# A change to a kernel

A Trainium2 kernel in Tile for eight cores. Each change is traced through the code before it is run; then its result is given, and at the end why.

## The inputs

The reference program's inputs, by name, type and shape, before any split over the cores:

~~~text
x: bfloat16 [4, 64, 64, 256]
L0_conv_in_w: bfloat16 [256, 256]
L0_conv_in_b: bfloat16 [256]
L0_conv_out_w: bfloat16 [256, 256]
L0_conv_out_b: bfloat16 [256]
L0_conv_off_w: bfloat16 [256, 144]
L0_conv_off_b: bfloat16 [144]
L0_conv_mask_w: bfloat16 [256, 72]
L0_conv_mask_b: bfloat16 [72]
L0_conv_dw_k: bfloat16 [256, 1, 3, 3]
L0_conv_bn_g: bfloat16 [256]
L0_conv_bn_b: bfloat16 [256]
L0_conv_bn_m: bfloat16 [256]
L0_conv_bn_v: bfloat16 [256]
L1_attn_Wt: bfloat16 [256, 32]
L1_attn_Wx: bfloat16 [32, 256]
L1_attn_bh: bfloat16 [32]
L1_attn_Wa: bfloat16 [32, 1]
L1_attn_ba: bfloat16 [1]
L1_ffn_attention_mask: bfloat16 [8, 1, 1, 4096]
L1_ffn_wr: bfloat16 [256, 1]
L1_ffn_br: bfloat16 [1]
L1_ffn_w1: bfloat16 [256, 1024]
L1_ffn_b1: bfloat16 [1024]
L1_ffn_w2: bfloat16 [1024, 256]
L1_ffn_b2: bfloat16 [256]
~~~

## The kernel

This version passes the check below. Parts that the changes do not touch are left out, as marked.

~~~python
from contextlib import ExitStack
import numpy as np
import ml_dtypes
from concourse import bass, mybir
from concourse.kernels.custom_comms.operand import DstId, remote_transfer
from concourse.kernels.custom_comms.subchip_allgather import plan as plan_pairs
from concourse.libnrt import PhysicalAddress, get_dma_mask_from_physical, logical_to_physical_core_id
F32 = mybir.dt.float32
BF = mybir.dt.bfloat16
AF = mybir.ActivationFunctionType
ALU = mybir.AluOpType
AX = mybir.AxisListType
PSUM = bass.MemoryType.PSUM
# ... lines 14 to 27 left out
def plan(squares, nch=8, yb=10, qb=4, ab=8, pb=8):
# ... lines 29 to 41 left out
    while True:
# ... lines 43 to 63 left out
        if f < nch * 8:
            eng, d = fsteps[f % 8]
# ... lines 66 to 98 left out
        for k, eng, d in (("T", "DVE", 0.6), ("A", "ACT", 0.947), ("P", "POOL", 2.15)):
            s = sq["D" if k == "T" else k]
            if h[k] < len(s):
                p = s[h[k]]
                c.append((eng, E("M", 2 * p + 1) if k == "T" else E("RS", 2 * p + 1), 0 if k != "A" else 2, d, (k, p)))
        if h["AP"] < nch * ndu:
            j = h["AP"]
            if j // ndu < nch - 1:
                c.append(("POOL", E("X", j), 1, 2.15, ("AP", j)))
            else:
                c.append(("DVE", E("X", j), 0, 1.14, ("AP", j)))
        c = [(round(max(free[e], r), 3), pr, e, d, t) for e, r, pr, d, t in c if r < inf]
        if not c:
            break
        st, _, eng, d, t = min(c)
        k, i = t
        if k in ("X", "GE") and not exp_set:
            exp_set = True
            st += 1.283
        free[eng] = st + d
        fin = end[t] = st + d + lat
        out.append((st, t))
# ... lines 121 to 138 left out
        if (k == "X" and i % ndu == ndu - 1) or (k == "GE" and i == 15):
# ... lines 140 to 143 left out
def kernel(tc, ins, outs):
# ... lines 145 to 147 left out
    V = nc.vector
# ... lines 149 to 180 left out
    with tc.tile_pool(name="const", bufs=1) as cp:
        ident = cp.tile([128, 128], BF, name="ident")
        identf = cp.tile([128, 128], F32, name="identf")
        edge_t = cp.tile([128, 8], F32, name="edge_t")
        row0 = cp.tile([128, 128], BF, name="row0")
        ones_f = cp.tile([128, 128], F32, name="ones_f")
        eps5 = cp.tile([128, 1], F32, name="eps5")
        t_sb = cp.tile([128, 16, 256], F32, name="t_sb")
        V.memset(row0[:], 0.0)
        V.memset(row0[0:1, :], 1.0)
        V.memset(ones_f[:], 1.0)
        V.memset(eps5[:], 1e-5)
        mid = cp.tile([128, 1], F32, name="mid")
        V.memset(mid[:], -MID)
        t_dram = nc.dram_tensor("t_save", [128, 16, 256], F32)
        f = attn_prepare(tc, ins, locals(), cp)
        conv_phase(tc, ins, locals(), f)
        attn_ffn(tc, ins, out, locals(), f)
def conv_phase(tc, ins, e, f):
    nc = tc.nc
    V = nc.vector
    G = nc.gpsimd
    act = nc.scalar.activation
    mm = nc.tensor.matmul
    half, pid = e["half"], e["pid"]
    ident, identf, row0, edge_t, eps5, t_sb = (e[k] for k in ("ident", "identf", "row0", "edge_t", "eps5", "t_sb"))
    x = ins["x"]
    with ExitStack() as stack:
        pa = stack.enter_context(tc.tile_pool(name="pa", bufs=1))
        pw = stack.enter_context(tc.tile_pool(name="pw", bufs=1))
        pf = stack.enter_context(tc.tile_pool(name="pfar", bufs=2))
        inner = stack.enter_context(ExitStack())
        pi = inner.enter_context(tc.tile_pool(name="pi", bufs=1))
        xo = pa.tile([128, 16, 256], BF, name="xo")
        xt = pi.tile([128, 16, 256], BF, name="xt")
        for tt, base in ((xo, half * 32), (xt, 32 - half * 32)):
            for q in range(2):
                for h in range(2):
                    eng = nc.sync if h == 0 else nc.scalar
                    src = x[0, bass.ds(base + h * 16 + q * 8, 8), :, :].rearrange("y x c -> x y c")
                    eng.dma_start(tt[h * 64 : h * 64 + 64, q * 8 : q * 8 + 8, :], src)
# ... lines 222 to 225 left out
        shift = pa.tile([128, 5, 128], BF, name="shift")
# ... lines 227 to 229 left out
        for i, nm in enumerate(("v", "g", "m", "b")):
            G.dma_start(bnp[:, i, :], ins["L0_conv_bn_" + nm][:].rearrange("(k p) -> p k", p=128))
            if i == 0:
                G.dma_start(dwk[:], ins["L0_conv_dw_k"][:].rearrange("(k p) a h w -> p k (a h w)", p=128))
        G.dma_start(edge_t[:], e["d_edge"][bass.ds(pid, 1), :, :].rearrange("a p c -> (a p) c"))
        inw = pi.tile([128, 2, 256], BF, name="inw")
        G.dma_start(inw[:], ins["L0_conv_in_w"][:].rearrange("(k p) o -> p k o", p=128))
        inb = pi.tile([1, 256], BF, name="inb")
        G.dma_start(inb[:], ins["L0_conv_in_b"][:].unsqueeze(0))
        offw = pi.tile([128, 2, 144], BF, name="offw")
        G.dma_start(offw[:], ins["L0_conv_off_w"][:].rearrange("(k p) o -> p k o", p=128))
        mskw = pi.tile([128, 2, 72], BF, name="mskw")
        G.dma_start(mskw[:], ins["L0_conv_mask_w"][:].rearrange("(k p) o -> p k o", p=128))
        rows = pi.tile([1, 216], BF, name="rows")
        G.dma_start(rows[:, 0:144], ins["L0_conv_off_b"][:].unsqueeze(0))
        G.dma_start(rows[:, 144:216], ins["L0_conv_mask_b"][:].unsqueeze(0))
        outw = pa.tile([128, 2, 256], BF, name="outw")
        for kk in range(2):
            src = ins["L0_conv_out_w"][:].rearrange("(g c) o -> c g o", c=32)[kk * 16 : kk * 16 + 16]
            G.dma_start(outw[:, kk, :], src)
        outb = pa.tile([128, 256], BF, name="outb")
        G.memset(outb[:], 0.0)
        G.dma_start(outb[0:1, :], ins["L0_conv_out_b"][:].unsqueeze(0))
# ... lines 253 to 256 left out
        W = pa.tile([128, 5, 16, 5, 8], BF, name="W")
        Wsh = pa.tile([128, 5, 16, 5, 8], BF, name="Wsh")
        G.memset(W[:], 0.0)
        G.memset(Wsh[:], 0.0)
# ... lines 261 to 273 left out
        sc = pa.tile([128, 2, 2], F32, name="sc")
        with tc.tile_pool(name="ps0", bufs=1, space=PSUM) as ps0:
# ... lines 276 to 283 left out
            for ti, tt in enumerate((xo, xt)):
                for y in range(16):
                    for k in range(2):
                        last = ti == 1 and y == 15 and k == 1
                        ch = tt[:, y, k * 128 : k * 128 + 128]
                        mm(gram[:, k, :], ch, ch, start=first, stop=last, skip_group_check=True)
                        mm(sums[:, k : k + 1], ch, onec[:], start=first, stop=last, skip_group_check=True)
# ... lines 291 to 296 left out
            junk = pi.tile([128, 128], F32, name="junk")
            for k in range(2):
                V.tensor_copy(st[:, k, 0:1], sums[:, k : k + 1])
                V.scalar_tensor_tensor(junk[:], gram[:, k, :], 1.0, identf[:], ALU.mult, ALU.mult, accum_out=st[:, k, 1:2])
# ... lines 301 to 316 left out
            for yb in range(2):
                for h in range(2):
                    for k in range(2):
# ... lines 320 to 322 left out
                        else:
                            V.tensor_scalar(dst, tps[k][yb][:, :, h, :], sc[:, k, 0:1], sc[:, k, 1:2], ALU.mult, ALU.add)
                if yb == 0:
                    for k in range(2):
                        act(xnT[:, k, 0:2, 2:66], tqs[:, k, 0:2, 1, :], AF.Identity, bias=sct[:, 0, k, 1:2], scale=sct[:, 0, k, 0:1])
                        V.tensor_scalar(xnT[:, k, 34:36, 2:66], tqs[:, k, 2:4, 0, :], sct[:, 1, k, 0:1], sct[:, 1, k, 1:2], ALU.mult, ALU.add)
        with tc.tile_pool(name="pst", bufs=1, space=PSUM) as pst:
            f["setup"](pst, pi, pa)
        omw = pi.tile([128, 2, 3, 9, 8], BF, name="omw")
        omb = pi.tile([128, 3, 9, 8], BF, name="omb")
        inwp = pa.tile([128, 2, 32, 8], BF, name="inwp")
        inbp = pi.tile([128, 32, 8], BF, name="inbp")
        G.memset(inbp[:], 0.0)
        rowe = pi.tile([128, 2, 128], BF, name="rowe")
        for i in range(2):
            G.tensor_scalar(rowe[:, i], row0[:], edge_t[:, i : i + 1], None, ALU.mult)
        G.memset(omb[:], 0.0)
        for k in range(2):
            for xy in range(2):
                G.tensor_copy(omw[:, k, xy], offw[:, k].rearrange("p (g k t) -> p t k g", g=8, t=2)[:, xy])
            G.tensor_copy(omw[:, k, 2], mskw[:, k].rearrange("p (g k) -> p k g", g=8))
        for xy in range(2):
            G.tensor_copy(omb[0:1, xy], rows[:, 0:144].rearrange("p (g k t) -> p t k g", g=8, t=2)[:, xy])
        G.tensor_copy(omb[0:1, 2], rows[:, 144:216].rearrange("p (g k) -> p k g", g=8))
        for k in range(2):
            G.tensor_copy(inwp[:, k].rearrange("p c g -> p g c"), inw[:, k].rearrange("p (g c) -> p g c", g=8))
        G.tensor_copy(inbp[0:1].rearrange("p c g -> p g c"), inb[:].rearrange("p (g c) -> p g c", g=8))
        OM = pa.tile([128, 16, 3, 72], F32, name="OM")
        xp = pa.tile([128, 20, 32, 8], BF, name="xp")
        ps2 = inner.enter_context(tc.tile_pool(name="ps2", bufs=2, space=PSUM))
        if True:
            def dwconv(rc):
                for k in range(2):
                    cps = ps2.tile([128, 8, 64], F32, name="cps")
                    for t in range(9):
                        dy, dx = t // 3 - 1, t % 3 - 1
                        mm(cps[:], diag[:, k, t, :], xnT[:, k, rc * 8 + 2 + dy : rc * 8 + 10 + dy, 2 + dx : 66 + dx], start=t == 0, stop=t == 8)
                    y0 = (rc % 2) * 8
                    e["silu"] = act(x1T[:, k, y0 : y0 + 8, rc // 2, :], cps[:], AF.Silu, bias=bnb[:, k : k + 1])
            def offsets(yp):
                ops = ps2.tile([128, 2, 216], F32, name="ops")
                for yy in range(2):
                    y = yp * 2 + yy
# ... lines 366 to 368 left out
                act(OM[:, yp * 2 : yp * 2 + 2].rearrange("p y a b -> p y (a b)"), ops[:], AF.Copy)
            def project(rb):
                xpp = ps2.tile([128, 4, 256], F32, name="xpp")
# ... lines 372 to 381 left out
                act(xp[:, rb * 4 : rb * 4 + 4].rearrange("p r c g -> p (r c g)"), xpp[:].rearrange("p r c -> p (r c)"), AF.Copy)
            far2 = pa.tile([128, 2, 8, 72], F32, name="far2")
            tops = [pa.tile([128, 8], F32, name=f"top{i}") for i in range(2)]
            idxs = [pa.tile([128, 8], mybir.dt.uint32, name=f"idx{i}") for i in range(2)]
            more = pa.tile([128, 2], F32, name="more")
            found = [None, None]
            io64 = pa.tile([128, 64], F32, name="io64")
            G.iota(io64[:], [[1, 64]], base=0, channel_multiplier=0, allow_small_or_imprecise_dtypes=True)
            bias_b = pi.tile([128, 2, 128], BF, name="bias_b")
            brow = pa.tile([128, 256], BF, name="brow")
            brp = ps2.tile([128, 256], F32, name="cps")
            for k in range(2):
                V.tensor_scalar(bias_b[:, k], e["ones_f"][:], sc[:, k, 1:2], None, ALU.mult)
                mm(brp[:], bias_b[:, k], inwp[:, k].rearrange("p c g -> p (c g)"), start=k == 0, stop=False)
            mm(brp[:], row0[:], inbp[:].rearrange("p c g -> p (c g)"), start=False, stop=True)
            act(brow[:], brp[:], AF.Copy)
            def search(yh):
                flat = far2[:, yh].rearrange("p y j -> p (y j)")
                V.max(out=tops[yh][:], in_=flat)
                V.max_index(out=idxs[yh][:], in_max=tops[yh][:], in_values=flat)
            def locate(pool, yh):
                tab = pool.tile([128, 6], F32, name="tab")
                at = lambda a: bass.IndirectOffsetOnAxis(ap=a, axis=0)
                G.indirect_dma_start(tab[:], None, e["d_tab"][:], at(idxs[yh][:, 0:1]))
                oi = pool.tile([128, 1], mybir.dt.uint32, name="oi")
                V.tensor_scalar(oi[:], tab[:, 0:1], edge_t[:, 7:8], 1728.0 * yh, ALU.add, ALU.add)
                go = pool.tile([128, 145], F32, name="go")
                G.indirect_dma_start(go[:], None, e["om_d"][:], at(oi[:]))
                pos = pool.tile([128, 2], F32, name="pos")
                V.scalar_tensor_tensor(pos[:, 0:1], go[:, 0:1], edge_t[:, 4:5], tab[:, 1:2], ALU.add, ALU.add)
                V.scalar_tensor_tensor(pos[:, 1:2], go[:, 72:73], edge_t[:, 5 + yh : 6 + yh], tab[:, 2:3], ALU.add, ALU.add)
                c0 = pool.tile([128, 2], F32, name="c0")
                V.tensor_scalar(c0[:], pos[:], 0.0, 62.0, ALU.max, ALU.min)
                V.tensor_scalar(c0[:], c0[:], -0.5, ROUND, ALU.add, ALU.add)
                V.tensor_scalar(c0[:], c0[:], -ROUND, None, ALU.add)
                tok = pool.tile([128, 1], mybir.dt.uint32, name="tok")
                V.scalar_tensor_tensor(tok[:], c0[:, 1:2], 64.0, c0[:, 0:1], ALU.mult, ALU.add)
                xg = pool.tile([128, 2, 512], BF, name="xg")
                for j in range(2):
                    G.indirect_dma_start(xg[:, j, :], None, x[0].rearrange("r c d -> (r c) d"), at(tok[:]), element_offset=j * 64 * 256)
                dd = pool.tile([128, 2, 2], F32, name="dd")
                V.tensor_tensor(dd[:, :, 0], pos[:], c0[:], ALU.subtract)
                V.tensor_scalar(dd[:, :, 1], dd[:, :, 0], -1.0, None, ALU.add)
                V.scalar_tensor_tensor(dd[:], dd[:], -1.0, dd[:], ALU.mult, ALU.min)
                V.tensor_scalar(dd[:], dd[:], 1.0, 0.0, ALU.add, ALU.max)
                cw = pool.tile([128, 5], F32, name="cw")
                for j in range(2):
                    V.tensor_scalar(cw[:, j * 2 : j * 2 + 2], dd[:, 0, :], dd[:, 1, j : j + 1], None, ALU.mult)
                V.tensor_reduce(cw[:, 4:5], cw[:, 0:4], AX.X, ALU.add)
                mg = pool.tile([128, 1], F32, name="mg")
                V.scalar_tensor_tensor(mg[:], tops[yh][:, 0:1], 1.0, go[:, 144:145], ALU.is_ge, ALU.mult)
                dg = pool.tile([128, 5, 128], BF, name="dg")
                for i in range(5):
                    V.tensor_scalar(dg[:, i], ident[:], cw[:, i : i + 1], None, ALU.mult)
                return tab, xg, dg, mg
            def sample(ps, pool, loc):
                tab, xg, dg, mg = loc
                vt = ps.tile([128, 2, 128], F32, name="fp")
                for k in range(2):
                    for i in range(4):
                        o = i % 2 * 256 + k * 128
                        mm(vt[:, k], xg[:, i // 2, o : o + 128], dg[:, i], start=(k == 0 and i == 0), stop=i == 3, skip_group_check=True)
                nt = pool.tile([128, 2, 128], BF, name="nt")
                for k in range(2):
                    act(nt[:, k], vt[:, k], AF.Identity, scale=sc[:, k, 0:1])
                pr = ps.tile([128, 256], F32, name="kq")
                for k in range(2):
                    mm(pr[:], nt[:, k], inwp[:, k].rearrange("p c g -> p (c g)"), start=k == 0, stop=False)
                mm(pr[:], dg[:, 4], brow[:], start=False, stop=True)
                S = pool.tile([128, 32, 8], BF, name="S")
# ... lines 452 to 463 stand in the diff
                top = pool.tile([1, 1], F32, name="top")
                V.tensor_reduce(top[:], ct[:], AX.X, ALU.max)
                V.tensor_scalar(top[:], top[:], -1.0, None, ALU.add)
                ni = pool.tile([1, 1], mybir.dt.int32, name="ni")
                V.tensor_copy(ni[:], top[:])
                n = nc.values_load(ni[0:1, 0:1], min_val=0, max_val=576)
                with tc.For_i(0, n, 1):
                    for yh in range(2):
# ... lines 472 to 478 stand in the diff
                        tab, mg = loc[0], loc[3]
# ... lines 480 to 493 stand in the diff
                            row = xo[:, yh * 8 + y, :]
                            V.scalar_tensor_tensor(row, dl[:], hot[:, 1, y : y + 1], row, ALU.mult, ALU.add)
            def weights(yh):
                ys = slice(yh * 8, yh * 8 + 8)
                S3 = [128, 8, 72]
                o2, ml = OM[:, ys, 0:2, :], OM[:, ys, 2, :]
                mx = pw.tile([128, 8, 8], F32, name="mx")
                me = pw.tile(S3, F32, name="me")
                kg = lambda a: a.rearrange("p y (k g) -> p y g k", g=8)
                k9 = lambda a: a.rearrange("p y (k g) -> p y k g", g=8)
                bc = lambda a: a[:].unsqueeze(2).to_broadcast([128, 8, 9, 8])
                V.tensor_reduce(mx[:], kg(ml), AX.X, ALU.max)
                V.tensor_tensor(k9(me[:]), k9(ml), bc(mx), ALU.subtract)
                act(me[:], me[:], AF.Exp)
                hat = pw.tile([128, 3, 8, 2, 72], BF, name="hat")
                ab = pw.tile([128, 8, 2, 72], F32, name="ab")
                act(ab[:], o2, AF.Abs)
                act(hat[:, 0], o2, AF.Relu, scale=-1.0)
                act(hat[:, 2], o2, AF.Relu)
                act(hat[:, 1], ab[:], AF.Identity, scale=-1.0, bias=1.0)
                V.tensor_reduce(mx[:], kg(me[:]), AX.X, ALU.add)
                V.reciprocal(mx[:], mx[:])
                V.tensor_tensor(k9(me[:]), k9(me[:]), bc(mx), ALU.mult)
                far = far2[:, yh]
                V.tensor_tensor(far[:], ab[:, :, 0, :], ab[:, :, 1, :], ALU.max)
                mb = pw.tile(S3, BF, name="mb")
                V.scalar_tensor_tensor(mb[:], far[:], 1.0, me[:], ALU.is_lt, ALU.mult)
                A = pw.tile([128, 3, 8, 72], BF, name="A")
                for ey in range(3):
                    V.tensor_tensor(A[:, ey], mb[:], hat[:, ey, :, 1, :], ALU.mult)
                for ex in range(3):
                    p_ = pw.tile([128, 3, 8, 72], BF, name=f"p{ex}")
                    eng = G if ex == 2 and yh == 0 else V
                    eng.tensor_tensor(p_[:], A[:], hat[:, ex, :, 0, :].unsqueeze(1).to_broadcast([128, 3, 8, 72]), ALU.mult)
                    for ey in range(3):
                        wv = W[:, ex : ex + 3, ys, ey : ey + 3, :].rearrange("p a y b g -> p a y (b g)")
                        eng.tensor_tensor(wv, wv, p_[:, ey].rearrange("p y (a q) -> p a y q", a=3), ALU.add)
                omv = e["om_d"][:].rearrange("(p y j) o -> p y (j o)", p=128, y=16)[:, ys]
                nc.sync.dma_start(omv[:, :, 0:144], OM[:, ys, 0:2, :].rearrange("p y a b -> p y (a b)"))
                nc.sync.dma_start(omv[:, :, 144:216], me[:])
                search(yh)
                V.tensor_scalar(more[:, yh : yh + 1], tops[yh][:, 1:2], 1.0, None, ALU.is_ge)
                found[yh] = locate(pf, yh)
                for i, d in enumerate((1, 3, 0, 4)):
                    s = d - 2
                    for h in range(2):
                        a, n = h * 64 + max(0, s), 64 - abs(s)
                        eng = (nc.sync, nc.scalar)[h]
                        eng.dma_start(Wsh[a : a + n, d, ys], W[a - s : a - s + n, d, ys])
            for rc in (0, 2):
                dwconv(rc)
            for yp in range(4):
                offsets(yp)
            for rc in (1, 3):
                dwconv(rc)
            for yp in range(4, 8):
                offsets(yp)
# ... lines 551 to 583 stand in the diff
                def accumulate(d, tf):
                    for j in range(2):
                        mm(zps[j][:], shift[:, d, :], tf[:, j * 512 : j * 512 + 512], start=count[0] == 0, stop=count[0] == 25)
                    count[0] += 1
                taps = [(d, dy) for d in (2, 1, 3, 0, 4) for dy in range(5)]
                pool_taps = [(2, 3), (2, 4), (1, 3), (1, 4), (3, 4), (0, 4), (4, 4)]
                rest = [t for t in taps if t not in pool_taps]
                slow = None
                for i, t in enumerate(rest):
                    if i % 5 in (0, 2) and i < 17:
                        if slow is not None:
# ... lines 595 to 612 stand in the diff
                    if last and j == 1:
                        V.tensor_copy(dst, zps[j][:])
                    else:
                        act(dst, zps[j][:], AF.Copy)
                zt = ps4.tile([128, 4, 2, 128], BF, name="zps0" if last else "zt")
                for y in range(4):
                    for k in range(2):
                        nc.tensor.transpose(zt[:, y, k, :], zb[:, y, k * 128 : k * 128 + 128], ident[:])
                ztb = pz.tile([128, 4, 2, 128], BF, name="ztb")
                flat = lambda a: a.rearrange("p y k c -> p (y k c)")
                if last:
                    act(flat(ztb[:, 0:2]), flat(zt[:, 0:2]), AF.Copy)
                    V.tensor_copy(flat(ztb[:, 2:4]), flat(zt[:, 2:4]))
                else:
                    act(flat(ztb[:]), flat(zt[:]), AF.Copy)
                for yy in range(2):
                    ops2 = ps4.tile([128, 2, 256], F32, name="zps1" if last and yy else "ops2")
                    for y2 in range(2):
                        y = yy * 2 + y2
                        for k in range(2):
                            mm(ops2[:, y2, :], ztb[:, y, k, :], outw[:, k, :], start=(k == 0 and y2 == 0), stop=False, skip_group_check=True)
                        mm(ops2[:, y2, :], row0[:], outb[:], start=False, stop=False, skip_group_check=True)
                        mm(ops2[:, y2, :], ident[:], xo[:, yq * 4 + y, :], start=False, stop=True, skip_group_check=True)
                    ya = yq * 4 + yy * 2
                    act(t_sb[:, ya : ya + 2, :], ops2[:], AF.Copy)
                f["tokens"](ps4, pz, yq, "zt")
                f["features"](ps4, yq, ("kq", "fp", "zt", "ops2", "zps0", "zps1", "zps2", "zps3") if last else ("fp",))
def pair_send(tc, dst, src):
    with tc.collective(replica_groups=CORES, shared_outs=[dst], sems=2) as cc:
        passed = cc.remote_sem_update_broadcast(cc.sems[1]).ins
        for arm in tc.SwitchCoreId([mybir.EngineType.Pool], n=256):
            me = plan_pairs(2, arm.node_id_4 & 1)[arm.pa.phys]
            (w,) = [w for w in me.writes if w.dst != arm.pa.phys]
            pa = PhysicalAddress.from_phys(w.dst)
            cc.remote_dma_fused([remote_transfer(dst_ids=[DstId(rid=pa.rid, pnc=pa.pnc)], dma_engine_mask=w.engines, remote_sem=cc.sems[0].sem, src=src, dst=dst)])
        cc.wait_inc(cc.sems[0], 8, acquire=[dst])
        cc.wait_inc(cc.sems[1], passed.remote_sem_inc(), acquire=[dst])
def attn_prepare(tc, ins, e, po):
    nc = tc.nc
    V = nc.vector
    act = nc.scalar.activation
    mm = nc.tensor.matmul
    ident, eps5, t_sb, ones_f, mid, t_dram = (e[k] for k in ("ident", "eps5", "t_sb", "ones_f", "mid", "t_dram"))
# ... lines 656 to 666 left out
    def setup(ps, pool, keep):
        signs.append(keep.tile([128, 4, 128], BF, name="sgq"))
        for w in range(2):
            nc.sync.dma_start(signs[w][:].rearrange("p a b -> p (a b)"), e["d_sg"][:, w * 512 : w * 512 + 512])
        wt = pool.tile([128, 2, 32], BF, name="wt", bufs=1)
        nc.sync.dma_start(wt[:], ins["L1_attn_Wt"][:].rearrange("(k p) u -> p k u", p=128))
        wx = pool.tile([32, 256], BF, name="wx", bufs=1)
        nc.sync.dma_start(wx[:], ins["L1_attn_Wx"][:])
        bh = pool.tile([128, 1], BF, name="bh", bufs=1)
        V.memset(bh[:], 0.0)
        for i in (1, 3):
            nc.sync.dma_start(bh[i * 32 : i * 32 + 32, :], ins["L1_attn_bh"][:].unsqueeze(1))
        nc.sync.dma_start(wa[:], ins["L1_attn_Wa"][:])
        V.tensor_copy(bhf[:], bh[:])
        for i in range(2):
            V.tensor_copy(wkq[:, :, i * 64 + 32 : i * 64 + 64], wt[:])
            wxp = ps.tile([128, 32], BF, name="wxp")
# ... lines 684 to 686 left out
        wabs = pool.tile([32, 2], F32, name="wabs", bufs=1)
        V.tensor_scalar(wabs[:, 0:1], wa[:], -1.0, None, ALU.mult)
        V.tensor_tensor(wabs[:, 0:1], wabs[:, 0:1], wa[:], ALU.max)
        wps = ps.tile([32, 1], F32, name="cps")
        mm(wps[:], ones_f[0:32, 0:32], wabs[:, 0:1], start=True, stop=True)
# ... lines 692 to 695 left out
        was = pool.tile([32, 1], BF, name="was", bufs=1)
        V.tensor_scalar(was[:], wa[:], wabs[:, 1:2], None, ALU.mult)
        cps = ps.tile([128, 4], F32, name="cps")
        for g in range(4):
            mm(cps[:, g : g + 1], sgt[0:32, g, :], was[:], start=g == 0, stop=g == 3, skip_group_check=True)
        V.tensor_copy(coef[:], cps[:])
    def tokens(ps, pool, c, tag):
# ... lines 703 to 705 left out
        for i in range(4):
            V.bn_stats(st[:, i, :], t_sb[:, c * 4 + i, :])
# ... lines 708 to 714 left out
        for i in range(4):
            if hh == 1 and i % 2 == 1:
                V.tensor_scalar(kv[:, i, :], t_sb[:, c * 4 + i, :], rs[:, i : i + 1], nb[:, i : i + 1], ALU.mult, ALU.add)
            else:
                act(kv[:, i, :], t_sb[:, c * 4 + i, :], AF.Identity, bias=nb[:, i : i + 1], scale=rs[:, i : i + 1])
        tp = ps.tile([128, 2, 4, 128], BF, name=tag)
# ... lines 721 to 724 left out
        act(lnT[:].rearrange("p k t -> p (k t)"), tp[:].rearrange("p k y t -> p (k y t)"), AF.Copy)
        kq = ps.tile([128, 512], F32, name="kq")
# ... lines 727 to 731 left out
        V.tensor_scalar(hi, hi, UNIT_MAX, None, ALU.min, ALU.max, accum_out=KV[:, hh, m0 : m0 + 1])
        V.tensor_scalar(hi, hi, -UNIT_MAX, None, ALU.max, ALU.min, accum_out=KV[:, hh, m0 + 1 : m0 + 2])
        low = slice(64, 128)
        V.scalar_tensor_tensor(hi[low], kq[low], bhf[low], hi[low], ALU.add, ALU.subtract)
        V.tensor_scalar(hi[low], hi[low], LOW_MAX, -LOW_MAX, ALU.min, ALU.max)
        nc.sync.dma_start(t_dram[:, c * 4 : c * 4 + 4, :], t_sb[:, c * 4 : c * 4 + 4, :])
        if c % 2 == 1:
            pair_send(tc, KVP[:, hh, :], KV[:, hh, :])
    def features(ps, c, tags):
        n = 0
        for dst in (Fk0, Fq):
            w = int(dst is Fq)
            src = KV[:, c // 2, 2048 + (c % 2) * 512 : 2560 + (c % 2) * 512]
            for t in range(4):
                fp = ps.tile([128, 512], F32, name=tags[n % len(tags)])
                n += 1
                mm(fp[:], signs[w][:, t, :], src, start=True, stop=True)
                act(dst[:, t, c * 512 : c * 512 + 512], fp[:], AF.Exp, bias=mid[:])
    return dict(Fk0=Fk0, Fq=Fq, features=features, KV=KV, KVP=KVP, sgt=sgt, coef=coef, wkq=wkq, wsum=wsum, setup=setup, tokens=tokens)
def attn_ffn(tc, ins, out, e, f):
    nc = tc.nc
    V = nc.vector
    act = nc.scalar.activation
    mm = nc.tensor.matmul
    KV, KVP, sgt, coef, Fk0, Fq = (f[k] for k in ("KV", "KVP", "sgt", "coef", "Fk0", "Fq"))
    with tc.tile_pool(name="pb", bufs=1) as pb:
# ... lines 758 to 760 left out
        nc.sync.dma_start(wr[:], ins["L1_ffn_wr"][:].rearrange("(k p) o -> p (k o)", p=128))
        br = pb.tile([128, 1], BF, name="br")
        nc.sync.dma_start(br[:], ins["L1_ffn_br"][:].unsqueeze(0).to_broadcast([128, 1]))
# ... lines 764 to 766 left out
        nc.sync.dma_start(w1[:], ins["L1_ffn_w1"][:].rearrange("(k p) o -> p k o", p=128))
        w2 = pb.tile([128, 8, 256], BF, name="w2")
        nc.sync.dma_start(w2[:], ins["L1_ffn_w2"][:].rearrange("(k p) o -> p k o", p=128))
        woth = pb.tile([128, 16], F32, name="woth")
        b1 = pb.tile([128, 8], BF, name="b1")
        nc.sync.dma_start(b1[:], ins["L1_ffn_b1"][:].rearrange("(k p) -> p k", p=128))
# ... lines 773 to 776 left out
        nc.sync.dma_start(b2[0:1, :], ins["L1_ffn_b2"][:].unsqueeze(0))
        with tc.tile_pool(name="pc", bufs=1) as pc:
# ... lines 779 to 786 left out
        with tc.If(bad > 0):
            exact_attention(tc, ins, e, locals())
        ffn(tc, ins, out, e, locals())
def unsafe(tc, e, f, pool):
    nc = tc.nc
    V = nc.vector
    ends = pool.tile([128, 4], F32, name="ends")
    for i, kv in enumerate((f["KV"], f["KVP"])):
        V.tensor_reduce(ends[:, i * 2 : i * 2 + 1], kv[:, :, 3072:3076], AX.XY, ALU.max)
        V.tensor_reduce(ends[:, i * 2 + 1 : i * 2 + 2], kv[:, :, 3072:3076], AX.XY, ALU.min)
    flags = pool.tile([128, 4], F32, name="flags")
    for i in range(4):
        V.tensor_scalar(flags[:, i : i + 1], ends[:, i : i + 1], UNIT_MAX * (1, -1)[i % 2], None, (ALU.is_ge, ALU.is_le)[i % 2])
    V.tensor_scalar(ends[0:32, 0:1], f["wsum"][:], ALPHA_MAX, None, ALU.is_gt)
    V.tensor_tensor(flags[0:32, 0:1], flags[0:32, 0:1], ends[0:32, 0:1], ALU.add)
    total = pool.tile([1, 1], F32, name="total")
    badi = pool.tile([1, 1], mybir.dt.int32, name="badi")
    with tc.tile_pool(name="psu", bufs=1, space=PSUM) as psu:
        sm = psu.tile([1, 4], F32, name="sm")
        nc.tensor.matmul(sm[:], e["ones_f"][:, 0:1], flags[:], start=True, stop=True)
        V.tensor_reduce(total[:], sm[:], AX.X, ALU.add)
    V.tensor_copy(badi[:], total[:])
    return nc.values_load(badi[0:1, 0:1], min_val=0, max_val=1024)
def exact_attention(tc, ins, e, f):
    nc = tc.nc
    V = nc.vector
    act = nc.scalar.activation
    mm = nc.tensor.matmul
    ident, eps5, t_sb, t_dram = (e[k] for k in ("ident", "eps5", "t_sb", "t_dram"))
# ... lines 816 to 819 left out
    with (
        tc.tile_pool(name="xa", bufs=1) as xa,
        tc.tile_pool(name="xb", bufs=2) as xb,
        tc.tile_pool(name="psx", bufs=2, space=PSUM) as psx,
    ):
        bh = xa.tile([32, 1], BF, name="xbh")
        nc.sync.dma_start(bh[:], ins["L1_attn_bh"][:].unsqueeze(1))
# ... lines 827 to 829 left out
        nc.sync.dma_start(wab[:], ins["L1_attn_Wa"][:].rearrange("u o -> o u").to_broadcast([128, 32]))
# ... lines 831 to 833 left out
        for b in range(32):
# ... lines 835 to 843 left out
            V.tensor_scalar(ks[:], kp[:], bhx[:], None, ALU.add)
# ... lines 845 to 850 left out
        nc.sync.dma_start(t_sb[:], t_dram[:])
        for qt in range(16):
            al = xa.tile([128, 4096], F32, name="xal")
            for u in range(32):
# ... lines 855 to 859 left out
                else:
                    V.scalar_tensor_tensor(al[:], kb[:], waf[:, u : u + 1], al[:], ALU.mult, ALU.add)
            mx = xb.tile([128, 1], F32, name="xmx")
            V.tensor_reduce(mx[:], al[:], AX.X, ALU.max)
            V.tensor_scalar(mx[:], mx[:], -1.0, None, ALU.mult)
            pr = xa.tile([128, 4096], BF, name="xpr")
            act(pr[:], al[:], AF.Exp, bias=mx[:])
            sm = xb.tile([128, 1], F32, name="xsm")
            V.tensor_reduce(sm[:], pr[:], AX.X, ALU.add)
            V.reciprocal(sm[:], sm[:])
            av = psx.tile([128, 256], F32, name="xav")
            for b in range(32):
                tp = psx.tile([128, 128], BF, name="xt")
                nc.tensor.transpose(tp[:], pr[:, b * 128 : b * 128 + 128], ident[:])
                pt = xb.tile([128, 128], BF, name="xpt")
                V.tensor_copy(pt[:], tp[:])
                mm(av[:], pt[:], block(b), start=b == 0, stop=b == 31)
            V.scalar_tensor_tensor(t_sb[:, qt, :], av[:], sm[:], t_sb[:, qt, :], ALU.mult, ALU.add)
            st = xb.tile([128, 6], F32, name="xst")
            mv = xb.tile([128, 2], F32, name="xmv")
            V.bn_stats(st[:], t_sb[:, qt, :])
# ... lines 881 to 885 left out
            V.tensor_scalar(l2[:], t_sb[:, qt, :], mv[:, 0:1], rs[:], ALU.subtract, ALU.mult)
# ... lines 887 to 893 left out
            V.tensor_scalar(wsb[:, qt : qt + 1], wp[:], brf[:], None, ALU.add)
            V.tensor_tensor(t_sb[:, qt, :], t_sb[:, qt, :], l2[:], ALU.add)
def attention(tc, e, f):
    nc = tc.nc
    V = nc.vector
    act = nc.scalar.activation
    mm = nc.tensor.matmul
    G = nc.gpsimd
    ident, eps5, t_sb = (e[k] for k in ("ident", "eps5", "t_sb"))
    KV, KVP, Fq, FqN, Fk, sgt, lnT2, wsb, wr, brf = (f[k] for k in ("KV", "KVP", "Fq", "FqN", "Fk", "sgt", "lnT2", "wsb", "wr", "brf"))
    yb, qb, ab, pb = 10, 4, 8, 8
    order = plan(SQUARES, 8, yb, qb, ab, pb)[0]
    mode = lambda p: SQUARES[p % len(SQUARES)]
    dual = lambda p: p % 5 in (1, 2, 4)
    with (
        tc.tile_pool(name="py", bufs=yb) as py,
        tc.tile_pool(name="pq", bufs=qb) as pq,
        tc.tile_pool(name="pA", bufs=ab) as pA,
        tc.tile_pool(name="pP", bufs=pb) as pP,
        tc.tile_pool(name="pacc", bufs=1) as pacc,
        tc.tile_pool(name="pln", bufs=1) as pln,
        tc.tile_pool(name="psD", bufs=3, space=PSUM) as psD,
        tc.tile_pool(name="psN", bufs=3, space=PSUM) as psN,
        tc.tile_pool(name="psA", bufs=1, space=PSUM) as psA,
        tc.manual_schedule(engines={mybir.EngineType.PE, mybir.EngineType.Activation, mybir.EngineType.DVE, mybir.EngineType.Pool}),
    ):
# ... lines 920 to 941 left out
        def finish(c, s):
# ... lines 943 to 951 left out
            elif s == 1:
# ... lines 953 to 956 left out
                for q in range(2):
                    V.scalar_tensor_tensor(t_sb[:, c * 2 + q, :], T[("av", c)][:, q, :], rd[:, q : q + 1], t_sb[:, c * 2 + q, :], ALU.mult, ALU.add)
                for q in range(2):
                    V.bn_stats(st[:, q, :], t_sb[:, c * 2 + q, :])
# ... lines 961 to 965 left out
            elif s == 3:
# ... lines 967 to 969 left out
                V.scalar_tensor_tensor(nw[:], mv[:, :, 1], eps5[:], nw[:], ALU.add, ALU.mult)
                V.tensor_scalar(nw[:], nw[:], -0.5, 1.5, ALU.mult, ALU.add)
                V.tensor_tensor(rs[:], rs[:], nw[:], ALU.mult)
                l2 = T["l2"] = pln.tile([128, 2, 256], BF, name="l2")
                for q in range(2):
                    V.tensor_scalar(l2[:, q, :], t_sb[:, c * 2 + q, :], mv[:, q, 0:1], rs[:, q : q + 1], ALU.subtract, ALU.mult)
# ... lines 976 to 987 left out
            else:
                V.tensor_scalar(wsb[:, qs], T["wp"][:], brf[:], None, ALU.add)
                V.tensor_tensor(t_sb[:, qs, :], t_sb[:, qs, :], T["l2"][:], ALU.add)
        for k, i in order:
# ... lines 992 to 999 left out
            elif k == "A":
                act(T[("y", i)][:], T[("y", i)][:], AF.Square)
            elif k == "P":
                G.tensor_tensor(T[("y", i)][:], T[("y", i)][:], T[("y", i)][:], ALU.mult)
# ... lines 1004 to 1011 left out
            elif k == "EV":
                A = fetch("A", p, pA, [128, 2, 512], F32)
                act(A[:, i % 2, :], T.pop(("al", i))[:], AF.Copy)
            elif k == "X":
                P = fetch("P", i, pP, [128, 2, 512], BF)
                act(P[:], T.pop(("A", i))[:], AF.Exp)
# ... lines 1018 to 1023 left out
            elif k == "AP":
                acc = fetch("acc", i // 8, pacc, [128, 2, 512], F32)
                eng = G
                if i % 8 == 0:
                    eng.tensor_copy(acc[:], T[("P", i)][:])
                elif i % 8 < 7:
                    eng.tensor_tensor(acc[:], acc[:], T[("P", i)][:], ALU.add)
                else:
                    accb = T[("accb", i // 8)] = pacc.tile([128, 2, 512], BF, name="accb", bufs=1)
                    eng.tensor_tensor(accb[:], acc[:], T[("P", i)][:], ALU.add)
# ... lines 1034 to 1042 left out
            elif k == "GM":
                D = T[("G", i)] = psD.tile([128, 512], F32, name="D")
                c0 = 2048 + (i % 2) * 512
                mm(D[:], sgt[:, i // 4, :], KVP[:, i % 4 // 2, c0 : c0 + 512], start=True, stop=True)
            elif k == "GE":
                act(Fk[1][:, i // 4, (i % 4) * 512 : (i % 4) * 512 + 512], T.pop(("G", i))[:], AF.Exp, bias=e["mid"][:])
            elif k == "F":
                finish(i // 8, i % 8)
def rank0_routes(slot):
    phys = [logical_to_physical_core_id(i, slot, trn_type="TRN2") for i in range(128)]
    routes = {}
    for i, ps in enumerate(phys):
        dst = phys[i - i % 8]
        mask = get_dma_mask_from_physical(ps, dst)
        routes[ps] = i % 8, dst, sum(1 << b for b in [b for b in range(16) if mask >> b & 1][:8])
    return routes
def ffn(tc, ins, out, e, f):
    nc = tc.nc
    V = nc.vector
    act = nc.scalar.activation
    mm = nc.tensor.matmul
    t_sb, ones_f, row0, identf, pid = (e[k] for k in ("t_sb", "ones_f", "row0", "identf", "pid"))
    lnT2, wsb, b1f, b2, w1, w2, woth = (f[k] for k in ("lnT2", "wsb", "b1f", "b2", "w1", "w2", "woth"))
    J, ROUNDS = 15, 7
    with tc.tile_pool(name="pf", bufs=1) as pf, tc.tile_pool(name="pg", bufs=2) as pg, tc.tile_pool(name="ps6", bufs=2, space=PSUM) as ps6:
        pair_send(tc, woth[:], wsb[:])
        wall = pf.tile([128, 32], F32, name="wall")
        V.tensor_copy(wall[:, 0:16], wsb[:])
        V.tensor_copy(wall[:, 16:32], woth[:])
        jt = pf.tile([128, J], F32, name="jt")
        nc.gpsimd.iota(jt[:], [[1, J]], base=1, channel_multiplier=0, allow_small_or_imprecise_dtypes=True)
        mm2 = pf.tile([128, 2], F32, name="mm2")
        V.tensor_reduce(mm2[:, 0:1], wall[:], AX.X, ALU.max)
        V.tensor_reduce(mm2[:, 1:2], wall[:], AX.X, ALU.min)
# ... lines 1077 to 1079 left out
        ex = pf.tile([2, 1], F32, name="ex")
        V.tensor_reduce(ex[:], tr[:], AX.X, ALU.max)
        d2 = pf.tile([2, 2], F32, name="d2")
        V.tensor_scalar(d2[:], identf[0:2, 0:2], ex[:], None, ALU.mult)
        bb = ps6.tile([128, 2], F32, name="sp")
        mm(bb[:], ones_f[0:2, :], d2[:], start=True, stop=True)
        lo = pf.tile([128, 1], F32, name="lo")
        rng = pf.tile([128, 1], F32, name="rng")
        tmp1 = pf.tile([128, 2], F32, name="tmp1")
        V.tensor_copy(tmp1[:], bb[:])
        V.tensor_tensor(rng[:], tmp1[:, 0:1], tmp1[:, 1:2], ALU.add)
        V.tensor_scalar(lo[:], tmp1[:, 1:2], -1.0, None, ALU.mult)
        steps = pf.tile([128, ROUNDS, J], F32, name="steps")
        rngs = pf.tile([128, ROUNDS], F32, name="rngs")
# ... lines 1094 to 1096 left out
        for it in range(ROUNDS):
            thr = pg.tile([128, J], F32, name="thr")
            V.tensor_scalar(thr[:], steps[:, it, :], lo[:], None, ALU.add)
            cmp = pg.tile([128, J, 32], F32, name="cmp")
            V.tensor_tensor(cmp[:], wall[:].unsqueeze(1).to_broadcast([128, J, 32]), thr[:].unsqueeze(2).to_broadcast([128, J, 32]), ALU.is_gt)
            cnt = pg.tile([128, J], F32, name="cnt")
            V.tensor_reduce(cnt[:], cmp[:], AX.X, ALU.add)
            ct = ps6.tile([128, J], F32, name="sp")
            mm(ct[:], ones_f[:], cnt[:], start=True, stop=True)
            jj = pg.tile([128, J], F32, name="jj")
            js = pg.tile([128, 1], F32, name="js")
            V.tensor_scalar(jj[:], ct[:], 2046.5, None, ALU.is_gt, ALU.add, accum_out=js[:])
            V.scalar_tensor_tensor(lo[:], js[:], rngs[:, it : it + 1], lo[:], ALU.mult, ALU.add)
        sel = pf.tile([128, 16], F32, name="sel")
        V.tensor_scalar(sel[:], wsb[:], lo[:], None, ALU.is_gt)
        V.tensor_tensor(sel[:], sel[:], wsb[:], ALU.mult)
        routes = [rank0_routes(i) for i in range(2)]
        hT = pf.tile([128, 8, 2048], BF, name="hT")
        ob = pf.tile([128, 16, 256], BF, name="ob")
        for cp in range(2):
            for hc in range(8):
                hp = ps6.tile([128, 2, 512], F32, name="hp")
                for j in range(2):
                    c = cp * 2 + j
                    for k in range(2):
                        mm(hp[:, j, :], w1[:, k, hc * 128 : hc * 128 + 128], lnT2[:, k, c * 4 : c * 4 + 4, :].rearrange("p y t -> p (y t)"), start=k == 0, stop=k == 1)
                act(hT[:, hc, cp * 1024 : cp * 1024 + 1024], hp[:].rearrange("p j t -> p (j t)"), AF.Gelu_apprx_tanh, bias=b1f[:, hc : hc + 1])
            for y in range(cp * 8, cp * 8 + 8, 2):
                yp = ps6.tile([128, 2, 256], F32, name="yp")
                for j in range(2):
# ... lines 1127 to 1140 stand in the diff
                    rank, to, mask = routes[arm.node_id_4 & 1][arm.pa.phys]
                    if rank:
                        pa = PhysicalAddress.from_phys(to)
                        cc.remote_dma_fused([remote_transfer(dst_ids=[DstId(rid=pa.rid, pnc=pa.pnc)], dma_engine_mask=mask, remote_sem=cc.sems[c].sem, src=mine, dst=og[:, rank, :])])
                    else:
                        cc.wait_inc(cc.sems[c], 56, acquire=[og[:]])
                with tc.If(pid == 0):
                    for r in range(8):
                        src = ob[:, y0 : y0 + n, :] if r == 0 else og[:, r, :].rearrange("p (y c) -> p y c", y=n)
                        dst = out[r // 2].rearrange("(f h y) x c -> f h x y c", f=2, h=2)[r % 2, :, :, y0 : y0 + n, :]
                        for h in range(2):
                            eng = nc.scalar if c > 0 and h else nc.sync
                            eng.dma_start(dst[h], src[h * 64 : h * 64 + 64])
            cc.wait_inc(cc.sems[-1], passed.remote_sem_inc(), acquire=[og[:] for og in ogs])
~~~

## The check

Each version is built for the chip and then run in the instruction-level simulator with its race detector on. The run must end, and the outputs must be finite and agree with the reference within bounds. A version can fail by a data race, a semaphore race, a deadlock, NaN or inf, wrong values, a read of memory that it has not written, or a refusal by the build. The simulator fills memory that was never written with NaN and refuses most reads of bytes that still belong to an earlier tile. Tile gives a tile its slot at its first write; tiles of one tag take their slots in the order in which the code first writes them, while other ready work may be reordered; a deadlock over slots is found when the kernel is built.

## Change 1, to the kernel above

~~~diff
--- before.py
+++ after.py
@@ -452,12 +452,12 @@
                 act(S[:].rearrange("p c g -> p (c g)"), pr[:], AF.Copy)
                 return S
             def remaining(pool, ps):
-                io = pool.tile([128, 576], F32, name="io")
-                G.iota(io[:], [[1, 576]], base=0, channel_multiplier=0, allow_small_or_imprecise_dtypes=True)
+                scratch = pw.tile([128, 2, 576], F32, name="ab")
+                io, junk = scratch[:, 0], scratch[:, 1]
+                G.iota(io, [[1, 576]], base=0, channel_multiplier=0, allow_small_or_imprecise_dtypes=True)
                 cnt = pool.tile([128, 3], F32, name="cnt")
-                junk = pool.tile([128, 576], F32, name="junk")
                 for yh in range(2):
-                    V.tensor_scalar(junk[:], far2[:, yh].rearrange("p y j -> p (y j)"), 1.0, None, ALU.is_ge, ALU.add, accum_out=cnt[:, yh : yh + 1])
+                    V.tensor_scalar(junk, far2[:, yh].rearrange("p y j -> p (y j)"), 1.0, None, ALU.is_ge, ALU.add, accum_out=cnt[:, yh : yh + 1])
                 V.tensor_tensor(cnt[:, 2:3], cnt[:, 0:1], cnt[:, 1:2], ALU.max)
                 ct = ps.tile([1, 128], F32, name="fp")
                 nc.tensor.transpose(ct[:], cnt[:, 2:3], identf[:])
@@ -472,7 +472,7 @@
                         flat = far2[:, yh].rearrange("p y j -> p (y j)")
                         last = pool.tile([128, 1], F32, name="last")
                         V.tensor_copy(last[:], idxs[yh][:, 0:1])
-                        V.scalar_tensor_tensor(flat, io[:], last[:], flat, ALU.not_equal, ALU.mult)
+                        V.scalar_tensor_tensor(flat, io, last[:], flat, ALU.not_equal, ALU.mult)
                         search(yh)
                         loc = locate(pool, yh)
                         S = sample(ps, pool, loc)
@@ -480,14 +480,14 @@
                         hot = pool.tile([128, 2, 8], F32, name="hot")
                         V.tensor_scalar(hot[:, 0], io64[:, 0:8], tab[:, 5:6], mg[:], ALU.is_equal, ALU.mult)
                         V.tensor_scalar(hot[:, 1], io64[:, 0:8], tab[:, 4:5], None, ALU.is_equal)
-                        z1 = pool.tile([128, 32, 8], BF, name="z1")
+                        z1 = pw.tile([128, 32, 8], BF, name="A")
                         V.tensor_tensor(z1[:], S[:], hot[:, 0].unsqueeze(1).to_broadcast([128, 32, 8]), ALU.mult)
-                        zt = ps.tile([128, 2, 128], BF, name="zt1")
+                        zt = ps.tile([128, 2, 128], BF, name="zt")
                         for k in range(2):
                             nc.tensor.transpose(zt[:, k, :], z1[:].rearrange("p c g -> p (c g)")[:, k * 128 : k * 128 + 128], ident[:])
-                        zs = pool.tile([128, 2, 128], BF, name="zs")
+                        zs = pw.tile([128, 2, 128], BF, name="p0")
                         V.tensor_copy(zs[:], zt[:])
-                        dl = ps.tile([128, 256], F32, name="dl")
+                        dl = ps.tile([128, 256], F32, name="ops2")
                         for k in range(2):
                             mm(dl[:], zs[:, k, :], outw[:, k, :], start=k == 0, stop=k == 1)
                         for y in range(8):
@@ -551,33 +551,27 @@
             weights(0)
             for rb in range(5):
                 project(rb)
-            weights(1)
-            fl = ps2.tile([1, 2], F32, name="cps")
-            mm(fl[:], e["ones_f"][:, 0:1], more[:], start=True, stop=True)
-            fs = pa.tile([1, 1], F32, name="fs")
-            V.tensor_reduce(fs[:], fl[:], AX.X, ALU.add)
-            fi = pa.tile([1, 1], mybir.dt.int32, name="fi")
-            V.tensor_copy(fi[:], fs[:])
             pre = nc.scalar.preload_act_table_set("natural_log_exp_and_others")
             tc.add_manual_dep(pre.ins, e["silu"].ins.name, mybir.DependencyInfo(mybir.DependencyClass.NoSync, mybir.DependencyReason.DATA), reason="table order")
             inner.close()
-        again = nc.values_load(fi[0:1, 0:1], min_val=0, max_val=256)
-        with tc.If(again > 0):
-            with tc.tile_pool(name="pr", bufs=1) as pr, tc.tile_pool(name="psr", bufs=1, space=PSUM) as psr:
-                remaining(pr, psr)
         with (
             tc.tile_pool(name="pt", bufs=4) as pt,
             tc.tile_pool(name="pz", bufs=2) as pz,
             tc.tile_pool(name="ps4", bufs=1, space=PSUM) as ps4,
         ):
             spots = []
+            def spot(h):
+                S = sample(ps4, pf, found[h])
+                WO = pf.tile([128, 8, 8], BF, name="WO")
+                V.tensor_scalar(WO[:].rearrange("p y g -> p (y g)"), io64[:], found[h][0][:, 3:4], found[h][3][:], ALU.is_equal, ALU.mult)
+                spots.append((S, WO))
             for yq in range(4):
                 ys = slice(yq * 4, yq * 4 + 4)
                 last = yq == 3
                 zps = [ps4.tile([128, 512], F32, name=f"zps{yq % 2 * 2 + j}") for j in range(2)]
                 count = [0]
                 def product(eng, d, dy):
-                    tmp = pt.tile([128, 4, 32, 8], BF, name="tmp" if eng is V else "tmpg", bufs=8 if eng is V else 4)
+                    tmp = pt.tile([128, 4, 32, 8], BF, name="tmp" if eng is V else "tmpg", bufs=7 if eng is V else 4)
                     w_ = (W if d == 2 else Wsh)[:, d, ys, dy, :].unsqueeze(2).to_broadcast([128, 4, 32, 8])
                     eng.tensor_tensor(tmp[:], xp[:, yq * 4 + dy : yq * 4 + dy + 4], w_, ALU.mult)
                     return d, tmp[:].rearrange("p y c g -> p (y c g)")
@@ -595,18 +589,28 @@
                             accumulate(*slow)
                         slow = product(G, *pool_taps[i // 5 * 2 + (i % 5) // 2])
                     accumulate(*product(V, *t))
-                    if yq == 0 and i in (2, 9):
-                        h = i // 9
-                        S = sample(ps4, pf, found[h])
-                        WO = pf.tile([128, 8, 8], BF, name="WO")
-                        V.tensor_scalar(WO[:].rearrange("p y g -> p (y g)"), io64[:], found[h][0][:, 3:4], found[h][3][:], ALU.is_equal, ALU.mult)
-                        spots.append((S, WO))
+                    if yq == 0 and i == 4:
+                        spot(0)
+                    if yq == 0 and i == 8:
+                        with tc.issue_after(pre.ins):
+                            weights(1)
                     if i == 14:
                         S, WO = spots[yq // 2]
-                        tmp = pt.tile([128, 4, 32, 8], BF, name="tmp", bufs=8)
+                        tmp = pt.tile([128, 4, 32, 8], BF, name="tmp", bufs=7)
                         V.tensor_tensor(tmp[:], S[:].unsqueeze(1).to_broadcast([128, 4, 32, 8]), WO[:, yq % 2 * 4 : yq % 2 * 4 + 4].unsqueeze(2).to_broadcast([128, 4, 32, 8]), ALU.mult)
                         accumulate(2, tmp[:].rearrange("p y c g -> p (y c g)"))
                 accumulate(*slow)
+                if yq == 0:
+                    fl = ps4.tile([1, 2], F32, name="fp")
+                    mm(fl[:], e["ones_f"][:, 0:1], more[:], start=True, stop=True)
+                    fs = pa.tile([1, 1], F32, name="fs")
+                    V.tensor_reduce(fs[:], fl[:], AX.X, ALU.add)
+                    fi = pa.tile([1, 1], mybir.dt.int32, name="fi")
+                    V.tensor_copy(fi[:], fs[:])
+                    spot(1)
+                    again = nc.values_load(fi[0:1, 0:1], min_val=0, max_val=256)
+                    with tc.If(again > 0):
+                        remaining(pf, ps4)
                 zb = pz.tile([128, 4, 256], BF, name="zb")
                 for j in range(2):
                     dst = zb[:, j * 2 : j * 2 + 2].rearrange("p y c -> p (y c)")
@@ -1127,14 +1131,18 @@
                     for hc in range(8):
                         mm(yp[:, j, :], hT[:, hc, (y + j) * 128 : (y + j) * 128 + 128], w2[:, hc, :], start=(hc == 0 and j == 0), stop=False, skip_group_check=True)
                     mm(yp[:, j, :], row0[:], b2[:], start=False, stop=True, skip_group_check=True)
-                act(ob[:, y : y + 2, :], yp[:], AF.Copy)
+                if cp == 0:
+                    act(ob[:, y : y + 2, :], yp[:], AF.Copy)
+                else:
+                    for j in range(2):
+                        V.scalar_tensor_tensor(ob[:, y + j, :], yp[:, j, :], sel[:, y + j : y + j + 1], t_sb[:, y + j, :], ALU.mult, ALU.add)
         chunks = [(0, 4), (4, 4), (8, 4), (12, 4)]
         ogs = [pf.tile([128, 8, n * 256], BF, name=f"og{c}") for c, (_, n) in enumerate(chunks)]
         with tc.collective(replica_groups=CORES, shared_outs=[og[:] for og in ogs], sems=len(chunks) + 1) as cc:
             passed = cc.remote_sem_update_broadcast(cc.sems[-1]).ins
             for c, (y0, n) in enumerate(chunks):
                 og = ogs[c]
-                for y in range(y0, y0 + n):
+                for y in range(y0, min(y0 + n, 8)):
                     V.scalar_tensor_tensor(ob[:, y, :], ob[:, y, :], sel[:, y : y + 1], t_sb[:, y, :], ALU.mult, ALU.add)
                 mine = ob[:, y0 : y0 + n, :].rearrange("p y c -> p (y c)")
                 for arm in tc.SwitchCoreId([mybir.EngineType.Pool], n=256):
~~~

### Trace

1. The hunks, in order.
   - `remaining`: `io` and `junk` become halves of a `pw` tile tagged `ab`.
   - Loop in `remaining`: `flat` reads `io` without `[:]`. `z1` moves to `pw` tag `A`, `zs` to `pw` tag `p0`, `zt1` to PSUM tag `zt`, `dl` to PSUM tag `ops2`.
   - Before the `pt` pools: `weights(1)`, the flag sum and the `If` are removed, together with the pools `pr` and `psr`.
   - Before the `yq` loop `spot(h)` is defined, and inside it `tmp` goes from 8 to 7 slots.
   - At `yq == 0`: `spot(0)` runs after i = 4 and `weights(1)` after i = 8. After the taps come the flag, `spot(1)`, and the `If` with `remaining(pf, ps4)`.
   - `ffn`: for `cp == 1` VectorE writes the final `ob` straight from PSUM, and the later loop stops at row 8.

2. `ab` as scratch. The old tile is `[128, 8, 2, 72]` F32, which is 1152 × 4 = 4608 bytes; the new one is `[128, 2, 576]`, also 4608 bytes. Its earlier owner is the `ab` of `weights(1)`, whose last reader is the `far` maximum, issued before the `If`. `G.iota(io, ...)` writes half 0 before the loop reads it, and `junk` is only an output beside `accum_out`. No other `ab` tile is requested inside the loop, so `io` survives every trip. This one closes.

3. `A` and `p0`. `z1` has 256 BF elements in a slot of 1728, and `zs` likewise. The `weights(1)` tiles `A` and `p0` are last read inside `weights(1)`, before the `If`. Each trip writes `z1` twice, and the transposes that read the first come before the second write. The slots can turn over.

4. Are pool lifetimes respected by the moved `weights(1)`? `inner.close()` ends `pi` and `ps2`. `weights` names `OM`, `W`, `Wsh`, `far2`, `tops`, `idxs`, `more` from `pa`, scratch from `pw`, and `locate(pf, 1)`. `sample` uses `sc`, `inwp`, `brow`, all from `pa`. None is in a closed pool. `Wsh[..., 8:16]` is first read at `yq = 2`, after its DMAs in code, and Tile supplies that wait. The flag's `more` column 1 is written by `weights(1)` before `mm(fl...)`.

5. PSUM. `ps4` has `bufs=1`, with tags `zps0` to `zps3`, `fp`, `kq`, `zt`, `ops2`: eight tags, eight banks. `zt` inside `remaining` is 512 bytes and `dl` is 1024 bytes, both within a bank. `fl` (`fp`) is read by `V.tensor_reduce` before the `vt` of `spot(1)`. The `zt` and `ops2` tiles of `remaining` come before the `yq = 0` ones in tag order and end with their own readers. Nothing new is needed in PSUM.

6. `ffn`. For `cp = 1`, y runs 8, 10, 12, 14, and `sel`, finished earlier, is indexed by `y + j`. The operation has one PSUM tensor (`yp`) and one SBUF tensor (`t_sb`); the Trainium skill's PSUM page allows VectorE at most one tensor input from PSUM, so it is legal. The chunk loop covers rows 0..3, 4..7, then `range(8, 8)` and `range(12, 8)`, both empty. Rows 8..15 therefore receive the formula exactly once.

7. `pf` as the pool of `remaining`. It has `bufs=2`, so each tag owns two slots. `locate(pf, 0)` and `locate(pf, 1)` take both slots of `tab`, `go`, `xg`, `dg`, `mg` and the rest. `found[0]` is last read by `spot(0)`, and `found[1]` by `spot(1)`, both ahead of the `If`. The third and fourth tiles in the loop can then take those slots.

8. The same count for tag `S`. `sample` contains `S = pool.tile([128, 32, 8], BF, name="S")`.
   - `spot(0)` calls `sample(ps4, pf, found[0])`: S number 1, slot 0.
   - `spot(1)`: S number 2, slot 1.
   - In `remaining`, `S = sample(ps, pool, loc)` now has `pool = pf`: yh = 0 gives S number 3, yh = 1 gives S number 4.
   Before the change `pool` was `pr`, which gave `S` a slot of its own.

9. When do slots 0 and 1 become free? The readers are in `S, WO = spots[yq // 2]` at i = 14. `spots[0]` is read at `yq = 0` and again at `yq = 1`; `spots[1]` at `yq = 2` and `yq = 3`. The `If` stands at the end of the taps of `yq = 0`. So S number 3 needs a slot whose last reader, the `tmp` product of `yq = 1`, is written after the `If`, and S number 4 needs the slot read last at `yq = 3`. `WO` has no third tile, so it is not affected.

10. Can those readers run ahead of the `If`? Read alone, the `yq = 1` product needs `S`, `WO` and a `tmp` slot, and its accumulation goes to `zps2` and `zps3`, so data alone does not forbid it. For `yq = 3` the chain is long: `zps0` and `zps1` of `yq = 0` must be evacuated to `zb`, then all taps of `yq = 1`, its evacuation to the second `zb`, then most of the taps of `yq = 3`, with `yq = 2` before it in `tmp` order. All of that stands after the runtime branch. The block is scheduled as one unit: its instructions cannot interleave with those outside. Its slots must thus all be obtainable where the unit stands. The only escape is for nearly three row groups of later work to be hoisted above a branch that precedes it in the code. No printed line asks for that, and the values loaded for the branch are ready long before.

11. The cycle, then: the write of S number 3 inside the `If` waits for the release of S number 1; that release waits for the `yq = 1` product; that product stands behind the `If`. S number 4 and S number 2 repeat it through `yq = 3`. It does not depend on `again` at run time, since slots are assigned when the kernel is built.

12. Other places. `tmp` with 7 slots only tightens overlap, because each product is followed at once by `accumulate`; the one delayed, `slow`, uses `tmpg`. `issue_after(pre.ins)` only puts later instructions behind `pre`, a table load that is itself tied only to the earlier `silu` activation and waits for no slot, so it makes no cycle. The reduction of 2048 bytes from `tmp` exceeds the small new `pf` tags (`cnt`, `top`, `ni`, `last`, `hot`), which together take a few hundred bytes.

13. Weighing. Races are left to Tile's own waits, and the scratch reuse, the PSUM tags and the `ffn` split close. The one fault is tag `S` in `pf`: four tiles for two slots, with the first two still to be read after the block that writes the last two. A deadlock over slots at build time is forecast; the remaining doubt is whether the scheduler can lift the later readers above the branch.

Verdict before the run: it deadlocks (chance of passing: 17 in 100).

### Result

The version passed the check.

## Why change 1 passed

A near version was refused by the build:

~~~text
ValueError: Not enough space for pool "pi" with 37.75 kb per partition, max_allocated=0 in MemoryType.SB. There was 37.125 kb per partition left
Pool allocated at kernel.py:236
~~~

From that version to this one:

~~~diff
--- before.py
+++ after.py
@@ -481,10 +481,10 @@
                         V.tensor_scalar(hot[:, 0], io64[:, 0:8], tab[:, 5:6], mg[:], ALU.is_equal, ALU.mult)
                         V.tensor_scalar(hot[:, 1], io64[:, 0:8], tab[:, 4:5], None, ALU.is_equal)
-                        z1 = pool.tile([128, 32, 8], BF, name="z1")
+                        z1 = pw.tile([128, 32, 8], BF, name="A")
                         V.tensor_tensor(z1[:], S[:], hot[:, 0].unsqueeze(1).to_broadcast([128, 32, 8]), ALU.mult)
                         zt = ps.tile([128, 2, 128], BF, name="zt")
                         for k in range(2):
                             nc.tensor.transpose(zt[:, k, :], z1[:].rearrange("p c g -> p (c g)")[:, k * 128 : k * 128 + 128], ident[:])
-                        zs = pool.tile([128, 2, 128], BF, name="zs")
+                        zs = pw.tile([128, 2, 128], BF, name="p0")
                         V.tensor_copy(zs[:], zt[:])
                         dl = ps.tile([128, 256], F32, name="ops2")
~~~

The nearest breaking point was space. `pf` has `bufs=2` and is open while `pi` exists, so every tag added to `pf` costs `pi` twice. `z1` and `zs` are 512 bytes each: 2048 bytes in two slots. In the near version both came from `pool`, which is `pf` in the call `remaining(pf, ps4)`, and the message reports 37.125 kb left for 37.75 kb, short by 640 bytes. `z1 = pw.tile([128, 32, 8], BF, name="A")` and `name="p0"` reuse 3456-byte slots and give 2048 bytes back, about 1.4 kb to spare. The rule, that one tag shares slots of the largest size, is Tile's; the shortage is the message's.

Tag `S` is the other risk: four tiles, two slots, with readers of the first two written after the `If`. They do not depend on it. Sums of row groups 2 and 3 need only `zps0` to `zps3` copied out, and the two `zb` slots take groups 0 and 1. The later tiles of tags `zt`, `ops2`, `kq` and `fp`, and the reads of `xo`, wait for the branch. So those products can likely be placed ahead of it. The build found no cycle; the actual placement is not shown, and no chip run is shown.

The trace in hindsight. Steps 10 and 11 failed, and step 13 carried their cycle into the verdict as the one fault. Step 10 granted that "data alone does not forbid it", then called the chain too long and took code order after the branch as a dependence. Following `zps{yq % 2 * 2 + j}` and `pz` with `bufs=2` would have shown that the last `S` reader at `yq == 3`, i = 14, needs no third `zb` and nothing from `remaining`. The `zt` of `yq = 0` does wait for the branch, and the `zt` of `yq = 1` comes after it in tag order, but that only keeps the two `zb` slots held. The stated rule that other ready work may be reordered then leaves no cycle.

Step 12 set the 2048 bytes saved in `tmp` against growth in `pf`. `tmp` lives in `pt`, opened after `inner.close()`, so it cannot help `pi`. Step 3 checked when the `A` and `p0` slots turn over, but not the space they save, which is what the near version lacked.

To carry over. When a tile inside an `If` needs a slot whose last reader is written later, trace whether that reader depends on the block before forecasting a slot deadlock. When tiles move into a longer-lived pool, count them times `bufs` against the pools open at the same time.
